# A change to a kernel

A Trainium2 kernel in raw Bass. Each change is traced through the code before it is run; then its result is given, and at the end why.

## The inputs

From the reference program:

~~~python
kernel_name = 'mk_seq_preln_d4_jaxref_r8_e7dad8'
~~~

The reference program's inputs, by name, type and shape:

~~~text
L0_attn_x: float32 [1, 2048, 128]
L0_attn_decay_logit: float32 [128]
L0_attn_W: float32 [128, 128]
L0_attn_b: float32 [128]
L0_attn_conv_w: float32 [128, 1, 5]
L0_attn_conv_b: float32 [128]
L0_ffn_gate_w: float32 [16, 128]
L0_ffn_w1: float32 [16, 128, 64]
L0_ffn_w3: float32 [16, 128, 64]
L0_ffn_w2: float32 [16, 64, 128]
L1_attn_W_qkv: float32 [128, 384]
L1_attn_ln_gamma: float32 [8]
L1_attn_ln_beta: float32 [8]
L1_attn_W_proj: float32 [128, 128]
L1_attn_b_proj: float32 [128]
L1_ffn_gate_w: float32 [16, 128]
L1_ffn_w_gate: float32 [16, 128, 64]
L1_ffn_w_up: float32 [16, 128, 64]
L1_ffn_w_down: float32 [16, 64, 128]
L1_ffn_ws_gate: float32 [128, 64]
L1_ffn_ws_up: float32 [128, 64]
L1_ffn_ws_down: float32 [64, 128]
L2_attn_W_qkva: float32 [384, 128]
L2_attn_gamma: float32 [128]
L2_ffn_Wg: float32 [128, 8]
L2_ffn_bg: float32 [8]
L2_ffn_W1: float32 [8, 128, 256]
L2_ffn_b1: float32 [8, 256]
L2_ffn_W2: float32 [8, 256, 128]
L2_ffn_b2: float32 [8, 128]
L3_attn_proj_mat: float32 [8, 128]
L3_attn_wq: float32 [128, 128]
L3_attn_bq: float32 [128]
L3_attn_wk: float32 [128, 128]
L3_attn_bk: float32 [128]
L3_attn_wv: float32 [128, 128]
L3_attn_bv: float32 [128]
L3_attn_wo: float32 [128, 128]
L3_attn_bo: float32 [128]
L3_attn_ln1_g: float32 [128]
L3_attn_ln1_b: float32 [128]
L3_attn_w1: float32 [128, 512]
L3_attn_b1: float32 [512]
L3_attn_w2: float32 [512, 128]
L3_attn_b2: float32 [128]
L3_attn_ln2_g: float32 [128]
L3_attn_ln2_b: float32 [128]
L3_ffn_W1: float32 [128, 512]
L3_ffn_b1: float32 [512]
L3_ffn_W2: float32 [512, 128]
L3_ffn_b2: float32 [128]
~~~

## The kernel

This version passes the check below. Parts that the changes do not touch are left out, as marked.

~~~python
from contextlib import ExitStack
import numpy as np
import concourse.bass as bass
from concourse import mybir
F32 = mybir.dt.float32
F32R = mybir.dt.float32r
U32 = mybir.dt.uint32
ALU = mybir.AluOpType
ACT = mybir.ActivationFunctionType
AX = mybir.AxisListType
P = 128
T = 2048
CH = 512
NC = T // CH
TL = CH // P
NH, HD = 16, 8
WIN = 64
TAPS = 5
# ... lines 19 to 22 left out
SPLIT = [
    ("gate0", 128), ("w1_0", 1024), ("w3_0", 1024), ("w2_0", 1024),
    ("wv1", 128), ("wproj", 128),
    ("gate1", 128), ("wg1", 1152), ("wu1", 1152), ("wd1", 1152),
    ("wqkva", 384),
    ("gate2", 128), ("w1_2", 2048), ("w2_2", 2048), ("b2_2", 128),
    ("wq3", 512), ("wk3", 512), ("wv3", 128), ("wo3", 128),
    ("w1_3", 512), ("w2_3", 512), ("fw1", 512), ("fw2", 512),
]
# ... lines 32 to 38 stand in the diff
]
MADE = [("wt0s", 128), ("taps", TAPS * 128), ("wqk1c", 256)]
def places(table, at=0):
    out = {}
    for name, n in table:
# ... lines 44 to 46 left out
SPLIT_AT, _end = places([s_ for s_ in SPLIT if s_[0] in (
    "gate0", "wv1", "wproj", "gate1", "wqkva", "gate2", "b2_2", "w2_2")] + MADE)
# ... lines 49 to 78 left out
PIECES = pieces()
READY_AT = {name: i + 1 for i, p in enumerate(PIECES) for name in p[2]}
# ... lines 81 to 103 left out
def build(nc, x_in, w_split, w_exact, w_raw, out):
    with ExitStack() as ctx:
        def sb(name, shape, dt=F32):
            return ctx.enter_context(nc.sbuf_tensor(name, shape, dt))
        def bank(name):
            return ctx.enter_context(nc.psum_tensor(name, [P, CH], F32))
        def sem(name):
            return ctx.enter_context(nc.semaphore(name))
        X = sb("X", [P, NC * TL, P])
        Z = sb("Z", [P, NC * TL, P])
        PAD = TAPS // 2
        XH = sb("XH", [P, T + 2 * PAD], F32R)
        XL = sb("XL", [P, T + 2 * PAD], F32R)
# ... lines 117 to 121 left out
        XN = sb("XN", [P, TL, P])
# ... lines 123 to 125 left out
        S0 = sb("S0", [P, T])
        B = sb("B", [P, 12, CH])
        buf = [B[:, i, :] for i in range(12)]
        rbuf = [sb(f"rbuf{i}", [P, CH], F32R) for i in range(4)]
        VB = sb("VB", [P, TL, NH // 2, 2, 2, HD + 1])
        KVT = sb("KVT", [P, 2, 4, P])
# ... lines 132 to 134 left out
        VEC = sb("VEC", [P, 32])
        G = [bank("gate_bank0"), bank("gate_bank1")]
        U = [bank("up_bank0"), bank("up_bank1")]
        SP = bank("spread_bank")
        Y = bank("y_bank")
        TN = bank("norm_bank")
        R = bank("route_bank")
# ... lines 142 to 158 left out
        RE = cut(TL * NH)
        RM = cut(TL * NH)
        RS_ = cut(TL * NH)
        EQ = cut(TL * NH * 4)
        SC2 = cut(TL * NH * 2)
        amax = cut(16)
        orec = cut(NH)
        wmean = cut(32)
# ... lines 167 to 174 stand in the diff
        epsv = VEC[:, 15:16]
        zero = VEC[:, 16:17]
        def raw(name, a=0, n=None):
            o, w = RAW_AT[name]
            return WR[:, o + a:o + a + (w - a if n is None else n)]
        ident = raw("ident")
# ... lines 181 to 183 left out
        piece_ready = sem("piece_ready")
        consts_ready = sem("consts_ready")
        decay_ready = sem("decay_ready")
        made_ready = sem("made_ready")
# ... lines 188 to 198 left out
        xl_ready = sem("xl_ready")
# ... lines 200 to 210 left out
        y_full = sem("y_full")
# ... lines 212 to 219 left out
        h_ready = sem("h_ready")
        hh_ready = sem("hh_ready")
        hl_ready = sem("hl_ready")
        down_done = sem("down_done")
        s_ready = sem("s_ready")
# ... lines 225 to 237 stand in the diff
        qk_ready = sem("qk_ready")
        s_full = sem("scores_full")
        s_read = sem("scores_read")
        p_ready = sem("probs_ready")
        p_turned = sem("probs_turned")
        pt_ready = sem("probs_t_ready")
        o_full = sem("o_full")
        o_read = sem("o_read")
        a_turned = sem("a_turned")
        a32_ready = sem("a32_ready")
        ah_ready = sem("ah_ready")
        al_ready = sem("al_ready")
# ... lines 250 to 260 left out
        m_ready_dve = sem("rounded_ready_dve")
        r_ready = sem("rest_ready")
        ab_ready = sem("abs_ready")
        cos_ready = sem("cos_ready")
        sin_ready = sem("sin_ready")
# ... lines 266 to 271 stand in the diff
            def __init__(self, eng, s):
                self.eng, self.s, self.n = eng, s, 0
            def __call__(self, ins):
                self.n += 1
                ins.then_inc(self.s, 1)
                self.eng.wait_ge(self.s, self.n)
        def chunk(ap2, c, pad=0):
            return ap2[:, bass.ds(c * CH + pad, CH)]
# ... lines 280 to 283 left out
        def count(stage, c):
            return NC * stage + c
        def wh(name, a=0, n=P):
            o = SPLIT_AT[name][0] + a
            return WH[:, o:o + n], WL[:, o:o + n]
# ... lines 289 to 291 left out
        def front_dve(v, chain, n, c, pos):
            m = count(n, c)
            src = front_source(n)
# ... lines 295 to 302 left out
            if pos == 0:
                if n == 0:
                    v.wait_ge(x_loaded[c], 16)
                else:
                    v.wait_ge(res_done, count(n - 1, c) + 1)
                read_stats(lambda j: src[:, c * TL + j, :], True)
            if pos == 1:
# ... lines 310 to 312 left out
                dst = (lambda j: Z[:, c * TL + j, :]) if n == 6 else (lambda j: XN[:, j, :])
# ... lines 314 to 332 left out
            if pos == 3:
                v.wait_ge(x32_ready, m + 1)
                nc.vector.tensor_copy(chunk(XH, c, PAD), X32[:, :]).then_inc(xh_ready, 1)
                v.wait_ge(xh_ready, m + 1)
                nc.vector.tensor_tensor(chunk(XL, c, PAD), X32[:, :], chunk(XH, c, PAD).bitcast(F32),
                                        ALU.subtract).then_inc(xl_ready, 1)
# ... lines 339 to 341 left out
            E, K = f.experts, f.topk
# ... lines 343 to 351 left out
            if pos == 5 and n != 3:
                v.wait_ge(logits_tok, r + 1)
                chain(nc.vector.tensor_reduce(rmax[:, :], Rv, AX.X, ALU.max))
                nc.vector.tensor_tensor(re, Rv, bcast(rmax[:, :].unsqueeze(2), [P, TL, E]),
                                        ALU.subtract).then_inc(shifted, 1)
# ... lines 357 to 399 left out
        def front_act(a, chain, n, c, pos):
# ... lines 401 to 408 left out
            if pos == 2:
# ... lines 410 to 414 left out
                elif n in (6, 7):
                    g_, b_ = ("g1_3", "e1_3") if n == 6 else ("g2_3", "e2_3")
# ... lines 417 to 423 left out
            E = f.experts
            r = f.router0 + c
            if pos == 4:
                a.wait_ge(logits_t, r + 1)
                bias = raw("bg2")[0:E, :] if n == 5 else zero[0:E, :]
# ... lines 429 to 445 left out
        def front_pe(pe, n, c, pos):
# ... lines 447 to 460 left out
            E = f.experts
# ... lines 462 to 481 left out
        def mm3(dst, w, x, start, stop):
            nc.tensor.matmul(dst, w[0], x[0], start=start, stop=False)
            nc.tensor.matmul(dst, w[0], x[1], start=False, stop=False)
            return nc.tensor.matmul(dst, w[1], x[0], start=False, stop=stop)
# ... lines 486 to 507 left out
        def y_bank_free(pe, t, c):
            if count(t, c):
                pe.wait_ge(yt_ready, count(t, c))
# ... lines 511 to 515 left out
        AO = [buf[0], buf[1]]
        MO = [buf[2], buf[3]]
        HO = [buf[4], buf[5], buf[6]]
        def body_start(eng, t, c):
            if count(t, c):
                eng.wait_ge(yt_ready, count(t, c))
        def count_y(t, c):
            return {0: 0, 2: NC, 6: 2 * NC}[t] + c
# ... lines 524 to 537 left out
        def ffn_pe(pe, f, c, hook):
# ... lines 539 to 548 left out
            def up(c, b):
                n = block_no(f, c, b)
                xs = (chunk(XH, c, PAD), chunk(XL, c, PAD))
                if in_stage(f, c, b, 2):
                    pe.wait_ge(act_done, n - 1)
                mm3(G[n % 2][:, :], wh(f.up, b * P), xs, True, True).then_inc(first_full, 1)
                if f.gate:
                    if in_stage(f, c, b, 2):
                        pe.wait_ge(mul_done, n - 1)
                    mm3(U[n % 2][:, :], wh(f.gate, b * P), xs, True, True).then_inc(second_full, 1)
# ... lines 559 to 588 left out
        def ffn_act(a, chain, f, c, hook):
            if c == 0:
                body_start(a, f.tail, 0)
            def act(c, b):
# ... lines 593 to 596 left out
                if f.gate:
                    nc.scalar.activation(AO[n % 2], G[n % 2][:, :], ACT.Silu).then_inc(act_done, 1)
                else:
                    bias = {"ffn2": "b1_2", "ffn3": "b1_3", "ffn4": "fb1"}[f.key]
                    nc.scalar.activation(AO[n % 2], G[n % 2][:, :], ACT.Relu, bias=raw(bias, b, 1))\
                        .then_inc(act_done, 1)
            def high(c, b):
# ... lines 604 to 607 left out
                nc.scalar.activation(rbuf[n % 2][:, :], HO[n % 3], ACT.Copy).then_inc(hh_ready, 1)
            def result(c):
                yt_free(a, f.tail, c)
                a.wait_ge(down_done, block_no(f, c, f.blocks - 1) + 1)
                bias = {"ffn3": raw("b2_3"), "ffn4": raw("fb2")}.get(f.key, zero)
                nc.scalar.activation(YT[:, :], Y[:, :], ACT.Identity, bias=bias).then_inc(yt_ready, 1)
# ... lines 614 to 623 left out
        def ffn_dve(v, chain, f, c, hook):
            if c == 0:
                body_start(v, f.tail, 0)
            def gate(c, b):
# ... lines 628 to 632 left out
                nc.vector.tensor_tensor(MO[n % 2], AO[n % 2], U[n % 2][:, :], ALU.mult).then_inc(mul_done, 1)
            def weigh(c, b):
                n = block_no(f, c, b)
                v.wait_ge(mul_done if f.gate else act_done, n + 1)
                if in_stage(f, c, b, 3):
                    v.wait_ge(hl_ready, n - 2)
                src = MO[n % 2] if f.gate else AO[n % 2]
                if b == f.plain_block:
                    nc.vector.tensor_copy(HO[n % 3], src).then_inc(h_ready, 1)
                else:
                    v.wait_ge(spread_full, f.spread0 + f.spread * c + b // f.spread_every + 1)
                    nc.vector.tensor_tensor(HO[n % 3], src, SP[:, :], ALU.mult).then_inc(h_ready, 1)
            def split(c, b):
# ... lines 646 to 649 left out
                nc.vector.tensor_copy(rbuf[n % 2][:, :], AO[n % 2]).then_inc(hh_ready, 1)
# ... lines 651 to 661 left out
        def low(e_, eng, f, n):
            eng.wait_ge(hh_ready, n + 1)
            e_.tensor_tensor(rbuf[2 + n % 2][:, :], AO[n % 2] if f.dense else HO[n % 3],
                             rbuf[n % 2][:, :].bitcast(F32), ALU.subtract).then_inc(hl_ready, 1)
# ... lines 666 to 671 left out
        def stage0_pe(pe, c, hook):
            if c == 0:
                pe.wait_ge(made_ready, 1)
                pe.wait_ge(xl_ready, NC)
            y_bank_free(pe, 0, c)
            for k in range(TAPS):
                mm3(Y[:, :], wh("taps", k * P), (chunk(XH, c, k), chunk(XL, c, k)), k == 0, False)
            pe.wait_ge(s_low, c + 1)
            mm3(Y[:, :], wh("wt0s"), (rbuf[0][:, :], rbuf[1][:, :]), False, True).then_inc(y_full, 1)
        def stage0_act(a, chain, c, hook):
            yt_free(a, 0, c)
            a.wait_ge(y_full, c + 1)
            nc.scalar.activation(YT[:, :], Y[:, :], ACT.Identity, bias=bias0).then_inc(yt_ready, 1)
        def stage0_dve(v, chain, c, hook):
            if c:
                v.wait_ge(y_full, c)
            nc.vector.tensor_copy(rbuf[0][:, :], chunk(S0, c)).then_inc(s_high, 1)
            v.wait_ge(s_high, c + 1)
# ... lines 690 to 861 stand in the diff
                    i = nc.vector.reciprocal(orec[rows, :].rearrange("p (q h) -> p q h", h=2),
                                             O[rows, :, w, :, HD])
                chain(i)
                for w in range(2):
# ... lines 866 to 896 stand in the diff
            xs = (chunk(XH, c, PAD), chunk(XL, c, PAD))
            pe.wait_ge(piece_ready, READY_AT["wqkva"])
            pe.wait_ge(xl_ready, count(4, c) + 1)
            mm3(U[0][:, :], wh("wqkva", 2 * P), xs, True, True).then_inc(scan_in, 1)
            mm3(G[1][:, :], wh("wqkva", P), xs, True, True).then_inc(scan_in, 1)
            mm3(G[0][:, :], wh("wqkva", 0), xs, True, True).then_inc(scan_in, 1)
        def scan_act(a, chain, c, hook):
            body_start(a, 4, c)
            a.wait_ge(scan_in, 3 * c + 1)
            nc.scalar.activation(buf[0], U[0][:, :], ACT.Sigmoid).then_inc(sig_ready, 1)
        def scan_dve(v, chain, c, hook):
            body_start(v, 4, c)
            v.wait_ge(sig_ready, c + 1)
            v.wait_ge(scan_in, 3 * c + 2)
            chain(nc.vector.tensor_tensor_scan(buf[1], buf[0], G[1][:, :], 0.0 if c == 0 else carry,
                                               ALU.mult, ALU.add))
# ... lines 913 to 915 left out
            nc.vector.tensor_tensor(YT[:, :], buf[1], G[0][:, :], ALU.mult).then_inc(yt_ready, 1)
# ... lines 917 to 933 left out
        KS = [FL.rearrange("p (g t) -> p g t", g=4),
# ... lines 935 to 939 left out
        def lin_proj_pe(pe, cp, s_):
            c = cp % NC
            xs = (chunk(XH, c, PAD), chunk(XL, c, PAD))
            k = proj_no(cp, s_)
            if s_ == 0:
                pe.wait_ge(xl_ready, count(6, c) + 1)
# ... lines 946 to 949 left out
            if s_ == VSTEP:
                mm3(PB[:, :], wh("wv3"), xs, True, True).then_inc(proj_full, 1)
            else:
                mm3(PB[:, :], wh("wk3" if cp < NC else "wq3", s_ * P), xs, True, True).then_inc(proj_full, 1)
# ... lines 954 to 959 left out
        def lin_turn_act(a, cp):
# ... lines 961 to 964 left out
            nc.scalar.activation(V4[:, cp % 2, :], PB[:, :], ACT.Copy).then_inc(v4_ready, 1)
        def lin_proj_act(a, cp, s_):
            k = proj_no(cp, s_)
            a.wait_ge(proj_full, k + 1)
            if s_ == VSTEP:
                if cp >= 1:
                    a.wait_ge(vt_turned, cp)
                nc.scalar.activation(VT3[:, :], PB[:, :], ACT.Identity, bias=raw("bv")).then_inc(proj_sb, 1)
# ... lines 973 to 975 left out
            nc.scalar.activation(P32[s_ % 2], PB[:, :], ACT.Identity,
                                 bias=raw("bk4" if cp < NC else "bq4", s_, 1)).then_inc(proj_sb, 1)
        def lin_split(g, cp, s_):
# ... lines 979 to 983 left out
            dst, lo = KS[cp % 2][:, s_, :], slice(P // 2, P)
            nc.gpsimd.tensor_scalar(dst, P32[s_ % 2], 1.0, 0.0, ALU.mult, ALU.add).then_inc(ks_high, 1)
# ... lines 986 to 989 left out
        def lin_phases(pe, q):
# ... lines 991 to 996 left out
            if cp < NC:
                i_, g_ = n // 4, n % 4
# ... lines 999 to 1001 left out
            else:
                g_, j = n // 4, n % 4
                nc.tensor.matmul(TB[q % AHEAD][:, :], WM[:, j, :], KS[cp % 2][:, g_, :],
                                 start=True, stop=True).then_inc(t_full, 1)
        def lin_use(pe, q):
            cp, n = q // UL, q % UL
            if cp < NC:
                i_, g_ = n // 4, n % 4
                rows = slice(32 * g_, 32 * g_ + 32)
# ... lines 1011 to 1020 left out
            else:
                c, g_, j = cp - NC, n // 4, n % 4
                rows = slice(32 * g_, 32 * g_ + 32)
# ... lines 1024 to 1038 left out
        def lin_round_act(a, q):
            if q < UALL and rounds_on_act(q):
# ... lines 1041 to 1043 left out
                nc.scalar.activation(MB[q % 2], TB[q % AHEAD][:, :], ACT.Identity, bias=roundv).then_inc(m_ready, 1)
        def lin_round_dve(v, q):
            if q < UALL and not rounds_on_act(q):
# ... lines 1047 to 1049 left out
                nc.vector.tensor_scalar(MB[q % 2], TB[q % AHEAD][:, :], ROUND, None, ALU.add).then_inc(m_ready_dve, 1)
# ... lines 1051 to 1071 left out
        def lin_trig(a, q):
# ... lines 1073 to 1075 left out
            nc.scalar.activation(CS[q % 2], AB[q % 2], ACT.Sin, scale=-TURN, bias=half_pi).then_inc(cos_ready, 1)
            nc.scalar.activation(SN[q % 2], RB[q % 2], ACT.Sin, scale=-TURN).then_inc(sin_ready, 1)
        def lin_rest(v, chain, q):
# ... lines 1079 to 1081 left out
            nc.vector.scalar_tensor_tensor(RB[q % 2], MB[q % 2], ROUND, TB[q % AHEAD][:, :],
                                           ALU.subtract, ALU.subtract).then_inc(r_ready, 1)
# ... lines 1084 to 1093 left out
        def lin_pe(pe, cp, hook):
            if cp == 0:
                body_start(pe, 6, 0)
                pe.wait_ge(piece_ready, READY_AT["wo3"])
# ... lines 1098 to 1127 left out
        def lin_act(a, cp, hook):
            if cp == 0:
                body_start(a, 6, 0)
                a.wait_ge(piece_ready, len(PIECES))
# ... lines 1132 to 1152 left out
                    project_act(a, cp - NC - 1)
                lin_hooks(n, hook, 6)
            if cp == 2 * NC - 1:
                output_act(a, NC - 1)
                project_act(a, NC - 1)
# ... lines 1158 to 1163 stand in the diff
                    lin_round_dve(v, 0)
# ... lines 1165 to 1170 stand in the diff
                            i = nc.vector.tensor_copy(at_(KVT[:, s_, j, :]), at_(TURNED[s_][:, j * P:(j + 1) * P]))
                    i.then_inc(kv_ready, 1)
                if n == 2 and cp > NC:
                    project_dve(v, cp - NC - 1)
                lin_hooks(n, hook, 7 if cp > NC else 2)
            if cp == 2 * NC - 1:
                project_dve(v, NC - 1)
        def output_act(a, c):
# ... lines 1179 to 1181 left out
            else:
                a.wait_ge(al_ready, NC + c)
            nc.scalar.activation(A32[:, :], OB[c % 2][:, :], ACT.Copy).then_inc(oq_read, 1)
        def project_pe(pe, c):
            y_bank_free(pe, 6, c)
            pe.wait_ge(al_ready, NC + c + 1)
            mm3(Y[:, :], wh("wo3"), (rbuf[0][:, :], rbuf[1][:, :]), True, True).then_inc(y_full, 1)
        def project_act(a, c):
            yt_free(a, 6, c)
            a.wait_ge(y_full, count_y(6, c) + 1)
            nc.scalar.activation(YT[:, :], Y[:, :], ACT.Identity, bias=raw("bo")).then_inc(yt_ready, 1)
        def project_dve(v, c):
            v.wait_ge(oq_read, c + 1)
            if c:
                v.wait_ge(y_full, count_y(6, c))
            nc.vector.tensor_copy(rbuf[0][:, :], A32[:, :]).then_inc(ah_ready, 1)
            v.wait_ge(ah_ready, NC + c + 1)
            nc.vector.tensor_tensor(rbuf[1][:, :], A32[:, :], rbuf[0][:, :].bitcast(F32), ALU.subtract)\
                .then_inc(al_ready, 1)
        roundv = VEC[:, 17:18]
        STAGES_ = [
# ... lines 1203 to 1205 left out
        def slots():
            tails = []
            for s_, (body, t, n) in enumerate(STAGES_):
                for c in range(NC):
# ... lines 1210 to 1214 left out
                    else:
                        nxt = STAGES_[s_ + 1][2] if s_ + 1 < len(STAGES_) else None
# ... lines 1217 to 1228 left out
                def hook(pos):
                    if pos == -1:
                        if tail:
                            do_tail(*tail)
                    elif front:
                        do_front(*front, pos)
# ... lines 1235 to 1246 left out
        def _(sp):
# ... lines 1248 to 1252 left out
            for i, (_, kind, _, _, col, n) in enumerate(PIECES):
                if i >= STAGES:
                    sp.wait_ge(piece_ready, i - STAGES + 1)
                src = w_split if kind == "split" else w_exact
                sp.dma_start(STG[:, i % STAGES, 0:n], src[:, col:col + n]).then_inc(piece_loaded[i % STAGES], 16)
            for c in range(NC):
                sp.wait_ge(res_done, count(8, c) + 1)
# ... lines 1260 to 1263 left out
        def _(g):
            chain = Chain(g, pool_chain)
            state = [0]
            def work(limit):
# ... lines 1268 to 1273 left out
                if PIECES[i][0] == 2:
                    g.wait_ge(yt_ready, count(1, 3) + 1)
                if PIECES[i][0] == 3:
                    g.wait_ge(yt_ready, count(3, 3) + 1)
                s_ = STG[:, i % STAGES, 0:n]
                if kind == "exact":
                    nc.gpsimd.tensor_scalar(WE[:, at_:at_ + n], s_, 1.0, 0.0, ALU.mult, ALU.add)\
                        .then_inc(piece_ready, 1)
                else:
                    hi = WH[:, at_:at_ + n]
                    chain(nc.gpsimd.tensor_scalar(hi, s_, 1.0, 0.0, ALU.mult, ALU.add))
                    nc.gpsimd.tensor_tensor(WL[:, at_:at_ + n], s_, hi.bitcast(F32), ALU.subtract)\
                        .then_inc(piece_ready, 1)
# ... lines 1287 to 1294 left out
                def hook(pos):
                    if pos >= 0 and front:
                        front_pool(g, chain, *front, pos)
# ... lines 1298 to 1313 left out
        def _(a):
            chain = Chain(a, act_chain)
            a.wait_ge(raw_loaded, 16)
            nc.scalar.activation(a_dec, raw("decay"), ACT.Sigmoid).then_inc(decay_ready, 1)
            a.wait_ge(consts_ready, 1)
            for c in range(NC):
                for pos in range(8):
                    front_act(a, chain, 0, c, pos)
            walk(1, a, chain, lambda n, c, pos: front_act(a, chain, n, c, pos), lambda t, c: None)
        @block.vector
        def _(v):
# ... lines 1325 to 1331 stand in the diff
                nc.vector.memset(t_[:, 0:PAD].bitcast(F32), 0.0)
                chain(nc.vector.memset(t_[:, T + PAD:T + 2 * PAD].bitcast(F32), 0.0))
            for s_ in range(2):
                nc.vector.memset(VB[64 * s_:64 * s_ + 64, :, :, :, s_, HD].rearrange("p i q w -> p (i q) w"), 1.0)
# ... lines 1336 to 1343 stand in the diff
            wm = WM[:, :, :].rearrange("p j m -> p (j m)")
            chain(nc.vector.tensor_copy(wm, WM32))
            for r_ in (32, 96):
                i = nc.vector.tensor_tensor(wm[r_:r_ + 32, :], WM32[r_:r_ + 32, :], wm[r_:r_ + 32, :].bitcast(F32),
                                            ALU.subtract)
            i.then_inc(phase_weights, 1)
            nc.vector.tensor_scalar(gam2, raw("gamma2"), float(np.sqrt(P)), None, ALU.mult)
            nc.vector.tensor_tensor(bias0, raw("b0"), raw("convb"), ALU.add).then_inc(consts_ready, 1)
            made = B[:, 0:2, :].rearrange("p a b -> p (a b)")
            for k in range(TAPS):
                nc.vector.tensor_scalar(made[:, P * (1 + k):P * (2 + k)], ident, raw("convw", k, 1), None, ALU.mult)
            w3 = raw("wqk1").rearrange("p (g d) -> p g d", d=HD)
            chain(nc.vector.tensor_reduce(wmean[:, :], w3, AX.X, ALU.add))
            chain(nc.vector.tensor_scalar(wmean[:, :], wmean[:, :], 1.0 / HD, None, ALU.mult))
            nc.vector.tensor_tensor(made[:, P * 6:P * 8].rearrange("p (g d) -> p g d", d=HD), w3,
                                    bcast(wmean[:, :].unsqueeze(2), [P, 32, HD]), ALU.subtract)
# ... lines 1360 to 1364 left out
            nc.vector.tensor_tensor(WL[:, o:o + 2 * CH], made, WH[:, o:o + 2 * CH].bitcast(F32), ALU.subtract)\
                .then_inc(made_ready, 1)
# ... lines 1367 to 1382 left out
def kernel(**inputs):
# ... lines 1384 to 1386 left out
    def rows(a):
# ... lines 1388 to 1397 left out
    def four_times(a):
        return np.tile(a.reshape(-1, 4, 1, P // 4), (1, 1, 4, 1)).reshape(-1, 4 * P)
    qkv = f["L1_attn_W_qkv"]
    z64 = np.zeros((P, 64), np.float32)
    w = {
# ... lines 1403 to 1411 left out
        "b2_2": rows(np.tile(np.stack([f["L2_ffn_b2"], np.zeros_like(f["L2_ffn_b2"])], axis=1).reshape(NH, P), (2, 1))),
        "wq3": four_times(f["L3_attn_wq"]), "wk3": four_times(f["L3_attn_wk"]), "wv3": f["L3_attn_wv"], "wo3": f["L3_attn_wo"],
        "w1_3": f["L3_attn_w1"], "w2_3": blocks(f["L3_attn_w2"]), "fw1": f["L3_ffn_W1"], "fw2": blocks(f["L3_ffn_W2"]),
        "wt0": f["L0_attn_W"].T, "proj": np.tile(f["L3_attn_proj_mat"], (NH, 1)),
        "decay": cols(f["L0_attn_decay_logit"]), "convw": f["L0_attn_conv_w"].reshape(P, TAPS),
        "b0": cols(f["L0_attn_b"]), "convb": cols(f["L0_attn_conv_b"]),
        "ln_g1": cols(np.tile(f["L1_attn_ln_gamma"], NH)), "ln_b1": cols(np.tile(f["L1_attn_ln_beta"], NH)),
        "bproj": cols(f["L1_attn_b_proj"]), "gamma2": cols(f["L2_attn_gamma"]),
        "bg2": rows(f["L2_ffn_bg"].reshape(-1, 1)), "b1_2": cols(f["L2_ffn_b1"].reshape(-1)),
# ... lines 1421 to 1424 left out
        "b2_3": cols(f["L3_attn_b2"]), "fb1": cols(f["L3_ffn_b1"]), "fb2": cols(f["L3_ffn_b2"]),
    }
    k = np.arange(P)
    w["ident"] = np.eye(P, dtype=np.float32)
    for at_, name in ((0, "q"), (NH, "k")):
# ... lines 1430 to 1435 stand in the diff
        sizes = dict(table)
        for n in names:
            assert w[n].shape == (P, sizes[n]), (n, w[n].shape, sizes[n])
        return np.ascontiguousarray(np.concatenate([w[n] for n in names], axis=1))
    order = [n for g in GROUPS for n in g]
    arrays = {
        "in_x": np.ascontiguousarray(f["L0_attn_x"].reshape(T, P)),
# ... lines 1443 to 1453 left out
~~~

## The check

Each version is built for the chip and then run in the instruction-level simulator with its race detector on. The run must end, and the outputs must be finite and agree with the reference within bounds. A version can fail by a data race, a semaphore race, a deadlock, NaN or inf, wrong values, a read of memory that it has not written, or a refusal by the build. The simulator fills memory that was never written with NaN and refuses most reads of bytes that still belong to an earlier tile.

## Change 1, to the kernel above

~~~diff
--- before.py
+++ after.py
@@ -32,7 +32,7 @@
 EXACT = [("sel16", 1024)]
 RAW = [
     ("ident", 128), ("wt0", 128), ("mean_q", 32), ("mean_k", 32), ("spread_q", 128), ("spread_k", 128), ("wqk1", 256), ("proj", 128), ("iota", 16),
-    ("head_of_4", 4), ("decay", 1), ("convw", TAPS), ("b0", 1), ("convb", 1), ("ln_g1", 1),
+    ("head_of_4", 4), ("head_mask", NH), ("decay", 1), ("convw", TAPS), ("b0", 1), ("convb", 1), ("ln_g1", 1),
     ("ln_b1", 1), ("bproj", 1), ("gamma2", 1), ("bg2", 1), ("b1_2", 16), ("bq4", 4), ("bk4", 4),
     ("bv", 1), ("bo", 1), ("g1_3", 1), ("e1_3", 1), ("g2_3", 1), ("e2_3", 1), ("b1_3", 4),
     ("b2_3", 1), ("fb1", 4), ("fb2", 1),
@@ -167,8 +167,6 @@
         sq_scratch = cut(P)
         mhalf = VEC[:, 0:1]
         a_dec, one_minus_a, bias0 = VEC[:, 1:2], VEC[:, 2:3], VEC[:, 3:4]
-        gm = [VEC[:, 4 + j:5 + j] for j in range(4)]
-        bm = [VEC[:, 8 + j:9 + j] for j in range(4)]
         gam2 = VEC[:, 12:13]
         half_pi = VEC[:, 13:14]
         carry = VEC[:, 14:15]
@@ -225,13 +223,13 @@
         s_high = sem("s_high")
         s_low = sem("s_low")
         qkv_full = sem("qkv_full")
-        squares = sem("squares")
         v_copied = sem("v_copied")
         v_turned = sem("v_turned")
         v_placed = sem("v_placed")
         var_full = sem("var_full")
         var_read = sem("var_read")
         rstd_qk = sem("rstd_qk")
+        masked = [sem("masked_dve"), sem("masked_pool")]
         rstd_full = sem("rstd_full")
         centred = sem("centred")
         qk_read = sem("qk_read")
@@ -266,6 +264,7 @@
         unit_used = sem("unit_used")
         kvf_ready = sem("kvf_ready")
         kv_turned = sem("kv_turned")
+        kvt_cleared = sem("kvt_cleared")
         kv_ready = sem("kv_ready")
         oq_read = sem("oq_read")
         class Chain:
@@ -690,172 +689,252 @@
             nc.vector.tensor_tensor(rbuf[1][:, :], chunk(S0, c), rbuf[0][:, :].bitcast(F32), ALU.subtract)\
                 .then_inc(s_low, 1)
         UN = 2 * TL
-        rows_done = sem("rows_done")
+        NU = NC * UN
+        HU = NH // 2
         GR = 2 * NH
-        sqq, sqk, qn, kn, QN, qc, kc = (buf[i_] for i_ in (0, 1, 0, 1, 2, 4, 5))
-        sdev, rstd = buf[3][0:GR, :], buf[6][0:GR, :]
-        KM = [buf[6 + j] for j in range(4)]
-        VTD = B[:, 10:12, :].rearrange("p a b -> p (a b)").rearrange("p (w s t) -> p w s t", s=2, t=WIN)
-        PRB = [buf[0], buf[1]]
-        PT = [buf[3], buf[4]]
-        AT = buf[5]
-        HU = NH // 2
+        QN = [S0[:, 0:CH], S0[:, CH:2 * CH]]
+        KN = [S0[:, 2 * CH:3 * CH], S0[:, 3 * CH:4 * CH]]
+        Zf = Z[:, :, :].rearrange("p a b -> p (a b)")
+        AT = [Zf[:, 0:CH], Zf[:, CH:2 * CH]]
+        qc, kc = Zf[:, 2 * CH:3 * CH], Zf[:, 3 * CH:4 * CH]
+        KM = [B[:, 4 * k_:4 * k_ + 4, :].rearrange("p a b -> p (a b)").rearrange("p (h t) -> p h t", h=NH)
+              for k_ in range(2)]
+        PRB = [buf[8], buf[9]]
+        PT = [buf[10], buf[11]]
+        WK = sb("WK", [P, 3, CH])
+        sqq, sqk = WK[:, 0, :], WK[:, 1, :]
+        sdev, rstd = WK[0:GR, 2, :], WK[0:GR, 0, :]
+        A32w = WK[:, 2, :]
+        VTD = KVT[:, :, :, :].rearrange("p s j m -> p (s j m)").rearrange("p (w s t) -> p w s t", s=2, t=WIN)
+        def attn_prepare_pe(pe, c, step):
+            xs = (chunk(XH, c, PAD), chunk(XL, c, PAD))
+            if step == 0:
+                pe.wait_ge(xl_ready, count(2, c) + 1)
+                if c:
+                    pe.wait_ge(v_placed, 2 * c)
+                mm3(R[:, :], wh("wqk1c", P), xs, True, True).then_inc(qkv_full, 1)
+            if step == 1:
+                y_bank_free(pe, 2, c - 1 if c else 0)
+                mm3(Y[:, :], wh("wqk1c", 0), xs, True, True).then_inc(qkv_full, 1)
+            if step == 2:
+                pe.wait_ge(centred, 2 * c + 2)
+                nc.tensor.matmul(R[0:GR, :], raw("mean_k"), sqk, start=True, stop=False)
+                nc.tensor.matmul(R[0:GR, :], raw("mean_q"), sqq, start=False, stop=True).then_inc(var_full, 1)
+                mm3(Y[:, :], wh("wv1"), xs, True, True).then_inc(qkv_full, 1)
+            if step == 3:
+                pe.wait_ge(rstd_qk, c + 1)
+                nc.tensor.matmul(R[:, :], raw("spread_k")[0:GR, :], rstd, start=True, stop=True).then_inc(rstd_full, 1)
+                pe.wait_ge(v_copied, c + 1)
+                nc.tensor.matmul(Y[:, :], raw("spread_q")[0:GR, :], rstd, start=True, stop=True).then_inc(rstd_full, 1)
+        def attn_values_pe(pe, c, half):
+            pe.wait_ge(v_copied, c + 1)
+            if half == 0:
+                pe.wait_ge(qk_read, 2 * c + 2)
+            else:
+                pe.wait_ge(v_placed, 2 * c + 1)
+            for w in range(4):
+                i = nc.tensor.transpose(R[:, w * P:(w + 1) * P],
+                                        VTD[:, 4 * half + w, :, :].rearrange("p s t -> p (s t)"), ident)
+            i.then_inc(v_turned, 1)
+        def attn_prepare_act(a, c, step):
+            if step in (0, 1):
+                src, sq, dst = ((R, sqk, kc), (Y, sqq, qc))[step]
+                a.wait_ge(qkv_full, 3 * c + 1 + step)
+                if c and step == 0:
+                    a.wait_ge(qk_ready, 2 * c)
+                nc.scalar.activation(sq, src[:, :], ACT.Square)
+                nc.scalar.activation(dst, src[:, :], ACT.Copy).then_inc(centred, 1)
+            if step == 2:
+                a.wait_ge(var_full, c + 1)
+                nc.scalar.activation(sdev, R[0:GR, :], ACT.Sqrt, bias=epsv[0:GR, :]).then_inc(var_read, 1)
+                a.wait_ge(qkv_full, 3 * c + 3)
+                if c:
+                    a.wait_ge(v_turned, 2 * c)
+                for s_ in range(2):
+                    i = nc.scalar.activation(VTD[:, :, s_, :], Y[:, :].rearrange("p (w t) -> p w t", t=WIN), ACT.Copy)
+                i.then_inc(v_copied, 1)
+        def attn_values_act(a, c, half):
+            a.wait_ge(v_turned, 2 * c + half + 1)
+            if c:
+                a.wait_ge(o_full, UN * (c - 1) + 4 * half + 4)
+            src = R[:, :].rearrange("p (i w q h d) -> p i w q h d", i=2, w=2, q=HU, h=2)
+            for s_ in range(2):
+                rows = slice(64 * s_, 64 * s_ + 64)
+                for i_ in range(2):
+                    for w in range(2):
+                        i = nc.scalar.activation(VB[rows, 2 * half + i_, :, w, s_, 0:HD],
+                                                 src[rows, i_, w, :, s_, :], ACT.Copy)
+            i.then_inc(v_placed, 1)
+        def attn_prepare_dve(v, c, step):
+            if step == 2:
+                v.wait_ge(var_read, c + 1)
+                nc.vector.reciprocal(rstd, sdev).then_inc(rstd_qk, 1)
+            if step == 3:
+                for k, (bank_, x, dst) in enumerate(((R, kc, KN), (Y, qc, QN))):
+                    v.wait_ge(rstd_full, 2 * c + k + 1)
+                    v.wait_ge(centred, 2 * c + k + 1)
+                    nc.vector.tensor_tensor(x, x, bank_[:, :], ALU.mult).then_inc(qk_read, 1)
+                    v.wait_ge(qk_read, 2 * c + k + 1)
+                    if c >= 2:
+                        v.wait_ge(s_full, UN * (c - 1))
+                    nc.vector.tensor_scalar(dst[c % 2], x, raw("ln_g1"), raw("ln_b1"), ALU.mult, ALU.add)\
+                        .then_inc(qk_ready, 1)
+        def attn_mask(e_, eng, tile, u, done):
+            c, i_ = tile // TL, tile % TL
+            if tile >= NC * TL:
+                return
+            eng.wait_ge(qk_ready, 2 * c + 1)
+            if tile >= 2:
+                eng.wait_ge(s_full, 2 * (tile - 2) + 1 + u)
+            for h in range(HU * u, HU * u + HU):
+                i = e_.tensor_scalar(KM[tile % 2][:, h, :], KN[c % 2][:, i_ * P:(i_ + 1) * P],
+                                     raw("head_mask", h, 1), None, ALU.mult)
+            i.then_inc(done, 1)
         def attn_pe(pe, c, hook):
-            t = 2
-            body_start(pe, t, c)
-            hook(-1)
-            y_bank_free(pe, t, c)
-            xs = (chunk(XH, c, PAD), chunk(XL, c, PAD))
-            if c == 0:
-                pe.wait_ge(made_ready, 1)
-                pe.wait_ge(piece_ready, READY_AT["wv1"])
-            pe.wait_ge(xl_ready, count(2, c) + 1)
-            mm3(G[0][:, :], wh("wqk1c", 0), xs, True, True).then_inc(qkv_full, 1)
-            mm3(G[1][:, :], wh("wqk1c", P), xs, True, True).then_inc(qkv_full, 1)
-            mm3(U[0][:, :], wh("wv1"), xs, True, True).then_inc(qkv_full, 1)
-            pe.wait_ge(squares, 2 * c + 1)
-            nc.tensor.matmul(U[1][0:GR, :], raw("mean_q"), sqq, start=True, stop=False)
-            pe.wait_ge(squares, 2 * c + 2)
-            nc.tensor.matmul(U[1][0:GR, :], raw("mean_k"), sqk, start=False, stop=True).then_inc(var_full, 1)
-            pe.wait_ge(v_copied, c + 1)
-            pe.wait_ge(var_read, c + 1)
-            for w in range(CH // WIN):
-                i = nc.tensor.transpose(U[w // 4][:, w % 4 * P:(w % 4 + 1) * P],
-                                        VTD[:, w, :, :].rearrange("p s t -> p (s t)"), ident)
-            i.then_inc(v_turned, 1)
-            pe.wait_ge(rstd_qk, c + 1)
-            nc.tensor.matmul(SP[:, :], raw("spread_q")[0:GR, :], rstd, start=True, stop=True).then_inc(rstd_full, 1)
-            nc.tensor.matmul(Y[:, :], raw("spread_k")[0:GR, :], rstd, start=True, stop=True).then_inc(rstd_full, 1)
-            def scores(n):
-                i_, u = n // 2, n % 2
-                if n == 0:
-                    pe.wait_ge(qk_ready, c + 1)
-                if n >= 2:
-                    pe.wait_ge(s_read, c * UN + n - 1)
-                for hl in range(HU):
-                    h = HU * u + hl
-                    g_, j = h // 4, h % 4
-                    if hl == 4:
-                        i.then_inc(rows_done, 1)
-                        pe.wait_ge(rows_done, c * UN + n + 1)
-                    for w in range(2):
-                        tok = slice(i_ * P + w * WIN, i_ * P + (w + 1) * WIN)
-                        i = nc.tensor.matmul(G[u][w * WIN:(w + 1) * WIN, hl * WIN:(hl + 1) * WIN],
-                                             QN[32 * g_:32 * g_ + 32, tok], KM[j][32 * g_:32 * g_ + 32, tok],
-                                             start=True, stop=True)
+            def scores(N):
+                if N >= NU:
+                    return
+                tile, u = N // 2, N % 2
+                c_, i_ = tile // TL, tile % TL
+                pe.wait_ge(masked[u], tile + 1)
+                if N % UN == 0:
+                    pe.wait_ge(qk_ready, 2 * c_ + 2)
+                if N >= 2:
+                    pe.wait_ge(s_read, N - 1)
+                for w in range(2):
+                    tok = slice(i_ * P + w * WIN, i_ * P + (w + 1) * WIN)
+                    i = nc.tensor.matmul(G[u][w * WIN:(w + 1) * WIN, :], QN[c_ % 2][:, tok],
+                                         KM[tile % 2][:, HU * u:HU * u + HU, w * WIN:(w + 1) * WIN],
+                                         start=True, stop=True)
                 i.then_inc(s_full, 1)
-            def turn(n):
-                u = n % 2
-                pe.wait_ge(p_ready, c * UN + n + 1)
-                if n == 0:
-                    pe.wait_ge(v_placed, c + 1)
-                if n >= 2:
-                    pe.wait_ge(pt_ready, c * UN + n - 1)
+            def turn(N):
+                u = N % 2
+                pe.wait_ge(p_ready, N + 1)
+                if N >= 2:
+                    pe.wait_ge(pt_ready, N - 1)
                 for q in range(4):
                     i = nc.tensor.transpose(U[u][:, q * P:(q + 1) * P], PRB[u][:, q * P:(q + 1) * P], ident)
                 i.then_inc(p_turned, 1)
-            def weigh(n):
-                i_, u = n // 2, n % 2
-                pe.wait_ge(pt_ready, c * UN + n + 1)
-                if u == 0 and i_:
-                    pe.wait_ge(o_read, c * TL + i_)
+            def weigh(N):
+                tile, u = N // 2, N % 2
+                pe.wait_ge(pt_ready, N + 1)
+                if N % (UN // 2) == 0:
+                    pe.wait_ge(v_placed, N // (UN // 2) + 1)
+                if u == 0 and tile:
+                    pe.wait_ge(o_read, tile)
                 for q in range(4):
                     pr = 4 * u + q
                     i = nc.tensor.matmul(SP[:, pr * 36:(pr + 1) * 36], PT[u][:, q * P:(q + 1) * P],
-                                         VB[:, i_, pr, :, :, :].rearrange("p a b d -> p (a b d)"),
+                                         VB[:, tile % TL, pr, :, :, :].rearrange("p a b d -> p (a b d)"),
                                          start=True, stop=True)
                 i.then_inc(o_full, 1)
-            scores(0)
+            nxt = c + 1 < NC
+            if c == 0:
+                body_start(pe, 2, 0)
+                pe.wait_ge(made_ready, 1)
+                pe.wait_ge(piece_ready, READY_AT["wv1"])
+                for step in range(4):
+                    attn_prepare_pe(pe, 0, step)
+                attn_values_pe(pe, 0, 0)
+                scores(0)
             for n in range(UN):
-                if n + 1 < UN:
-                    scores(n + 1)
-                turn(n)
-                if n:
-                    weigh(n - 1)
-                hook(n)
-            weigh(UN - 1)
-            attn_project_pe(pe, c)
+                N = c * UN + n
+                if n == 6 and nxt:
+                    attn_prepare_pe(pe, c + 1, 3)
+                scores(N + 1)
+                turn(N)
+                if N:
+                    weigh(N - 1)
+                if n == 0:
+                    attn_values_pe(pe, c, 1)
+                    if c == 0:
+                        hook(-1)
+                if n == 1 and c:
+                    attn_turn_pe(pe, c - 1)
+                if n == 2 and c:
+                    attn_project_pe(pe, c - 1)
+                attn_hooks(n, c, hook, 3)
+                if n in (3, 4, 5) and nxt:
+                    attn_prepare_pe(pe, c + 1, n - 3)
+                if n == 7 and nxt:
+                    attn_values_pe(pe, c + 1, 0)
+            if not nxt:
+                weigh(NU - 1)
+                attn_turn_pe(pe, c)
+                attn_project_pe(pe, c)
+        def attn_hooks(n, c, hook, tail_at):
+            if n == tail_at and c:
+                hook(-1)
+            for pos in {2: (2, 3), 3: ()}.get(n, (n,)):
+                hook(pos)
+        def attn_turn_pe(pe, c):
+            pe.wait_ge(o_read, (c + 1) * TL)
+            if c + 1 < NC:
+                pe.wait_ge(qk_read, 2 * c + 4)
+            for j in range(TL):
+                i = nc.tensor.transpose(Y[:, j * P:(j + 1) * P], AT[c % 2][:, j * P:(j + 1) * P], ident)
+            i.then_inc(a_turned, 1)
         def attn_project_pe(pe, c):
-            pe.wait_ge(o_read, (c + 1) * TL)
-            pe.wait_ge(s_read, (c + 1) * UN)
-            for j in range(TL):
-                i = nc.tensor.transpose(G[0][:, j * P:(j + 1) * P], AT[:, j * P:(j + 1) * P], ident)
-            i.then_inc(a_turned, 1)
             pe.wait_ge(piece_ready, READY_AT["wproj"])
-            y_bank_free(pe, 2, c)
             pe.wait_ge(al_ready, c + 1)
             mm3(Y[:, :], wh("wproj"), (rbuf[0][:, :], rbuf[1][:, :]), True, True).then_inc(y_full, 1)
+        def attn_out_act(a, c):
+            a.wait_ge(a_turned, c + 1)
+            if c:
+                a.wait_ge(al_ready, c)
+            nc.scalar.activation(A32w, Y[:, :], ACT.Copy).then_inc(a32_ready, 1)
         def attn_project_act(a, c):
-            a.wait_ge(a_turned, c + 1)
-            nc.scalar.activation(buf[11], G[0][:, :], ACT.Copy).then_inc(a32_ready, 1)
             yt_free(a, 2, c)
             a.wait_ge(y_full, count_y(2, c) + 1)
             nc.scalar.activation(YT[:, :], Y[:, :], ACT.Identity, bias=raw("bproj")).then_inc(yt_ready, 1)
         def attn_project_dve(v, c):
             v.wait_ge(a32_ready, c + 1)
-            nc.vector.tensor_copy(rbuf[0][:, :], buf[11]).then_inc(ah_ready, 1)
+            if c:
+                v.wait_ge(y_full, count_y(2, c))
+            nc.vector.tensor_copy(rbuf[0][:, :], A32w).then_inc(ah_ready, 1)
             v.wait_ge(ah_ready, c + 1)
-            nc.vector.tensor_tensor(rbuf[1][:, :], buf[11], rbuf[0][:, :].bitcast(F32), ALU.subtract)\
+            nc.vector.tensor_tensor(rbuf[1][:, :], A32w, rbuf[0][:, :].bitcast(F32), ALU.subtract)\
                 .then_inc(al_ready, 1)
         def attn_act(a, chain, c, hook):
-            body_start(a, 2, c)
-            a.wait_ge(qkv_full, 3 * c + 1)
-            nc.scalar.activation(sqq, G[0][:, :], ACT.Square).then_inc(squares, 1)
-            nc.scalar.activation(qc, G[0][:, :], ACT.Copy)
-            a.wait_ge(qkv_full, 3 * c + 2)
-            nc.scalar.activation(sqk, G[1][:, :], ACT.Square).then_inc(squares, 1)
-            nc.scalar.activation(kc, G[1][:, :], ACT.Copy).then_inc(centred, 1)
-            a.wait_ge(qkv_full, 3 * c + 3)
-            for s_ in range(2):
-                i = nc.scalar.activation(VTD[:, :, s_, :], U[0][:, :].rearrange("p (w t) -> p w t", t=WIN), ACT.Copy)
-            i.then_inc(v_copied, 1)
-            a.wait_ge(var_full, c + 1)
-            nc.scalar.activation(sdev, U[1][0:GR, :], ACT.Sqrt, bias=epsv[0:GR, :]).then_inc(var_read, 1)
-            a.wait_ge(v_turned, c + 1)
-            for b_ in range(2):
-                src = U[b_][:, :].rearrange("p (i w q h d) -> p i w q h d", i=2, w=2, q=HU, h=2)
-                for s_ in range(2):
-                    rows = slice(64 * s_, 64 * s_ + 64)
-                    for i_ in range(2):
-                        for w in range(2):
-                            i = nc.scalar.activation(VB[rows, 2 * b_ + i_, :, w, s_, 0:HD],
-                                                     src[rows, i_, w, :, s_, :], ACT.Copy)
-            i.then_inc(v_placed, 1)
-            def probs(n):
-                a.wait_ge(sub_done, c * UN + n + 1)
-                nc.scalar.activation(PRB[n % 2], PRB[n % 2], ACT.Exp).then_inc(p_ready, 1)
-            def evac(n):
-                a.wait_ge(p_turned, c * UN + n + 1)
-                if n >= 2:
-                    a.wait_ge(o_full, c * UN + n - 1)
-                nc.scalar.activation(PT[n % 2], U[n % 2][:, :], ACT.Copy).then_inc(pt_ready, 1)
-            probs(0)
+            nxt = c + 1 < NC
+            def probs(N):
+                a.wait_ge(s_read, N + 1)
+                nc.scalar.activation(PRB[N % 2], PRB[N % 2], ACT.Exp).then_inc(p_ready, 1)
+            def evac(N):
+                a.wait_ge(p_turned, N + 1)
+                if N >= 2:
+                    a.wait_ge(o_full, N - 1)
+                nc.scalar.activation(PT[N % 2], U[N % 2][:, :], ACT.Copy).then_inc(pt_ready, 1)
+            if c == 0:
+                body_start(a, 2, 0)
+                for step in range(3):
+                    attn_prepare_act(a, 0, step)
+                attn_values_act(a, 0, 0)
             for n in range(UN):
-                if n + 1 < UN:
-                    probs(n + 1)
-                evac(n)
-                hook(n)
-            attn_project_act(a, c)
-        sub_done = s_read
+                N = c * UN + n
+                probs(N)
+                if N:
+                    evac(N - 1)
+                if n == 1:
+                    attn_values_act(a, c, 1)
+                if n == 1 and c:
+                    attn_out_act(a, c - 1)
+                if n == 3 and c:
+                    attn_project_act(a, c - 1)
+                attn_hooks(n, c, hook, 3)
+                if n in (3, 4, 5) and nxt:
+                    attn_prepare_act(a, c + 1, n - 3)
+            if nxt:
+                attn_values_act(a, c + 1, 0)
+            else:
+                evac(NU - 1)
+                attn_out_act(a, c)
+                attn_project_act(a, c)
         def attn_dve(v, chain, c, hook):
-            body_start(v, 2, c)
-            hook(-1)
-            v.wait_ge(var_read, c + 1)
-            nc.vector.reciprocal(rstd, sdev).then_inc(rstd_qk, 1)
-            v.wait_ge(centred, c + 1)
-            v.wait_ge(rstd_full, 2 * c + 1)
-            nc.vector.tensor_tensor(qn, qc, SP[:, :], ALU.mult).then_inc(qk_read, 1)
-            v.wait_ge(qk_read, 2 * c + 1)
-            nc.vector.tensor_scalar(QN, qn, raw("ln_g1"), raw("ln_b1"), ALU.mult, ALU.add)
-            v.wait_ge(rstd_full, 2 * c + 2)
-            nc.vector.tensor_tensor(kn, kc, Y[:, :], ALU.mult).then_inc(qk_read, 1)
-            v.wait_ge(qk_read, 2 * c + 2)
-            for j in range(4):
-                i = nc.vector.tensor_scalar(KM[j], kn, gm[j], bm[j], ALU.mult, ALU.add)
-            i.then_inc(qk_ready, 1)
-            v.wait_ge(qk_ready, c + 1)
-            def finish(i_):
-                v.wait_ge(o_full, c * UN + 2 * i_ + 2)
+            nxt = c + 1 < NC
+            def finish(tile):
+                v.wait_ge(o_full, 2 * tile + 2)
+                c_, i_ = tile // TL, tile % TL
                 O = SP[:, 0:HU * 36].rearrange("p (q w h d) -> p q w h d", q=HU, w=2, h=2)
                 for w in range(2):
                     rows = slice(64 * w, 64 * w + 64)
@@ -866,31 +945,50 @@
                     rows = slice(64 * w, 64 * w + 64)
                     for h2 in range(2):
                         i = nc.vector.tensor_tensor(
-                            AT[rows, i_ * P:(i_ + 1) * P].rearrange("p (q h d) -> p q h d", h=2, d=HD)[:, :, h2, :],
+                            AT[c_ % 2][rows, i_ * P:(i_ + 1) * P].rearrange("p (q h d) -> p q h d", h=2, d=HD)[:, :, h2, :],
                             O[rows, :, w, h2, 0:HD],
                             bcast(orec[rows, :].rearrange("p (q h) -> p q h", h=2)[:, :, h2].unsqueeze(2),
                                   [64, HU, HD]), ALU.mult)
                 i.then_inc(o_read, 1)
+            if c == 0:
+                body_start(v, 2, 0)
+                for step in range(4):
+                    attn_prepare_dve(v, 0, step)
+                attn_mask(nc.vector, v, 0, 0, masked[0])
             for n in range(UN):
+                N = c * UN + n
                 u = n % 2
-                v.wait_ge(s_full, c * UN + n + 1)
+                v.wait_ge(s_full, N + 1)
                 Sv = G[u][:, :].rearrange("p (h k) -> p h k", k=WIN)
                 chain(nc.vector.tensor_reduce(amax[:, HU * u:HU * u + HU], Sv, AX.X, ALU.max))
-                if n >= 2:
-                    v.wait_ge(p_turned, c * UN + n - 1)
+                if N >= 2:
+                    v.wait_ge(p_turned, N - 1)
                 nc.vector.tensor_tensor(PRB[u].rearrange("p (h k) -> p h k", k=WIN), Sv,
                                         bcast(amax[:, HU * u:HU * u + HU].unsqueeze(2), [P, HU, WIN]), ALU.subtract)\
                     .then_inc(s_read, 1)
-                if n:
-                    hook(n - 1)
-                if u == 1 and n > 1:
-                    finish(n // 2 - 1)
-            hook(UN - 1)
-            finish(TL - 1)
-            attn_project_dve(v, c)
+                if n == 6 and nxt:
+                    attn_prepare_dve(v, c + 1, 3)
+                if u == 0:
+                    attn_mask(nc.vector, v, N // 2 + 1, 0, masked[0])
+                    if N:
+                        finish(N // 2 - 1)
+                if n == 0 and c == 0:
+                    hook(-1)
+                if n == 2 and c:
+                    attn_project_dve(v, c - 1)
+                attn_hooks(n, c, hook, 4)
+                if n == 5 and nxt:
+                    attn_prepare_dve(v, c + 1, 2)
+            if not nxt:
+                finish(NU // 2 - 1)
+                attn_project_dve(v, c)
         def attn_pool(g, chain, c, hook, work):
+            if c == 0:
+                attn_mask(nc.gpsimd, g, 0, 1, masked[1])
             for n in range(UN):
-                hook(n)
+                if n % 2 == 0:
+                    attn_mask(nc.gpsimd, g, c * TL + n // 2 + 1, 1, masked[1])
+                attn_hooks(n, c, hook, 4)
                 work()
         def scan_pe(pe, c, hook):
             body_start(pe, 4, c)
@@ -1158,6 +1256,7 @@
         def lin_dve(v, chain, cp, hook):
             if cp == 0:
                 body_start(v, 6, 0)
+                nc.vector.memset(KVT[:, :, :, :].rearrange("p s j m -> p (s j m)"), 0.0).then_inc(kvt_cleared, 1)
             for n in range(UL):
                 q = UL * cp + n
                 if q == 0:
@@ -1165,6 +1264,7 @@
                 lin_rest(v, chain, q)
                 if cp == NC and n == 1:
                     v.wait_ge(kv_turned, 1)
+                    v.wait_ge(kvt_cleared, 1)
                     for s_ in range(2):
                         for j in range(4):
                             at_ = lambda ap2: ap2.rearrange("p (g k d) -> p g k d", g=4, d=HD)[:, :, j, :]
@@ -1325,7 +1425,6 @@
             chain = Chain(v, dve_chain)
             for ap, value in ((mhalf, -0.5), (half_pi, float(np.pi / 2)), (epsv, EPS), (zero, 0.0), (roundv, ROUND)):
                 nc.vector.memset(ap, value)
-            nc.vector.memset(KVT[:, :, :, :].rearrange("p s j m -> p (s j m)"), 0.0)
             WM32 = buf[11]
             nc.vector.memset(VB[:, :, :, :, :, :].rearrange("p i q w h d -> p (i q w h d)"), 0.0)
             for t_ in (XH, XL):
@@ -1336,8 +1435,6 @@
             v.wait_ge(raw_loaded, 16)
             for j in range(4):
                 mask = raw("head_of_4", j, 1)
-                nc.vector.tensor_scalar(gm[j], raw("ln_g1"), mask, None, ALU.mult)
-                nc.vector.tensor_scalar(bm[j], raw("ln_b1"), mask, None, ALU.mult)
                 i = nc.vector.tensor_scalar(WM32[:, j * P:(j + 1) * P], raw("proj"), mask,
                                             1.0 / (float(np.sqrt(HD)) * 2.0 * float(np.pi)), ALU.mult, ALU.mult)
             chain(i)
@@ -1430,6 +1527,7 @@
         w["mean_" + name] = (k[:, None] // HD + at_ == k[None, :2 * NH]).astype(np.float32) / HD
         w["spread_" + name] = rows((k[:2 * NH, None] == k[None, :] // HD + at_).astype(np.float32))
     w["iota"] = np.tile(np.arange(16, dtype=np.float32), (P, 1))
+    w["head_mask"] = (k[:, None] // HD == np.arange(NH)[None, :]).astype(np.float32)
     w["head_of_4"] = (k[:, None] // HD % 4 == np.arange(4)[None, :]).astype(np.float32)
     w["sel16"] = rows(((k[:2 * NH, None] % NH) == np.arange(8 * P)[None, :] // (P // 2)).astype(np.float32))
     def pack(names, table):
~~~

### Trace

**Step 1. Hunks in order.**
- RAW gains `("head_mask", NH)`, 16 columns.
- `gm`/`bm` views of VEC are dropped.
- `squares` is dropped; `masked` (two semaphores) and `kvt_cleared` are added.
- The attention body is rewritten. `QN`/`KN` move to S0. `AT`, `qc`, `kc` move to Z. `KM` takes buf 0–7, `PRB` 8–9, `PT` 10–11. WK is new, `VTD` lies on KVT, and `rows_done` goes. Banks: R and Y for preparation, G scores, U turns, SP output.
- `finish` writes `AT[c_ % 2]`; the vector and Pool loops are new.
- The KVT memset moves from startup into `lin_dve`, with a wait before the copies.
- The startup `gm`/`bm` writes go; `w["head_mask"]` is made.

**Step 2. Shapes and operands.** `head_mask` is (128,1)//8 == (1,16), so (128,16), which matches NH in `pack`. Each KM is 4×512 = 2048 = 16×128. VTD needs 8·2·64 = 1024, and KVT has 2·4·128 = 1024. A score matmul has 128×64 stationary, 128×8×64 moving and 64×512 output: 512 fp32, one bank. w = 0 and 1 write partitions 0–63 and 64–127, different quadrants, so one start cannot clear the other's bits (the Trainium skill's PSUM page makes the zero region bank × written quadrants). The moving operand is 3-D against a 2-D output. Element counts agree; whether the builder compares ranks is not printed. Pool's masks touch SBUF only. WK adds 6 KiB, and the space total cannot be formed.

**Step 3. Is the mathematics kept?** Old KM was kn·gm+bm with the mask folded in, contracted over a 32-row group. New KN = kn·ln_g1+ln_b1, then times the mask of head h, contracted over 128 rows. Rows outside the head give zero, so the sums agree. Step 0 takes `wh("wqk1c", P)`, the key half, into R, and Act pairs `(R, sqk, kc)`; Y pairs with q. `mean_k` goes with sqk and `spread_k` with R. Consistent.

**Step 4. First preparation, c=0.** PE sends qkv_full 1 and 2, then waits `centred` 2. Act gives both after square and copy. PE writes var_full 1, then wv1 into Y; Act's copy out of Y was covered by centred. Act makes sdev, var_read 1, waits qkv_full 3, and gives v_copied 1. DVE gives rstd_qk 1. PE step 3 overwrites R (sdev's read precedes rstd_qk) and Y (v_copied). DVE waits rstd_full 1 and centred 1 for kc, then 2 and 2 for qc. qk_read and qk_ready reach 2. PE then turns values into R after qk_read 2. No cycle.

**Step 5. WK overlaps.** rstd lies on sqq: DVE writes it after var_read, hence after PE read sqq. sdev and `A32w` share WK row 2. In body c, Act writes A32w(c−1) at n=1 and sdev(c+1) at n=5. Between them `attn_project_act` at n=3 waits y_full, which PE gives only after al_ready, so DVE has finished with A32w. Conversely A32w(c) is written in body c+1 after a_turned, which waits qk_read 2c+4, long after the reciprocal. Both directions close.

**Step 6. Main loop.** Body 0:
- n=0: scores(1) needs masked[1] ≥ 1, from Pool's tile 0. turn(0) needs p_ready 1, from Act after s_read 1.
- n=1: scores(2) needs masked[0] ≥ 2, which DVE issued at n=0. weigh(0) needs pt_ready 1, from Act's `evac(0)` at n=1, and v_placed 1.
- n=2: DVE `finish(0)` waits o_full 2, from weigh(1) at PE n=2. That needs pt_ready 2, and Act's `evac(1)` follows probs(2), whose s_read 3 DVE issues before finish.
- n=6: PE step 3 stands before scores(7) and waits rstd_qk 2. DVE issues it at n=5 after var_read 2; Act at n=5 answers PE's n=5 var_full. DVE n=5 needs s_full 6, from PE n=4. No circle.
- n=7: scores(8) needs masked[0] ≥ 5 (DVE n=6, tile 4), qk_ready 4, s_read 7: all issued.

In body 3, scores(32) returns, masks for tile 16 return, and weigh(31) runs after `evac(31)`.

**Step 7. Reuse of KM and KN.** Tile 4, u=0 overwrites tile 2's half after s_full 2·2+1 = 5, which is scores(4), the right one. For u=1 it is 6. KN of chunk 2 overwrites chunk 0 after s_full 8. Those scores followed both masked counters, so Pool's and DVE's KN reads are ordered too.

**Step 8. R and Y in later bodies.** Step 0 for c+1 waits v_placed 2(c+1), covering Act's n=1 read. Step 1 for c+1 waits yt_ready 8+c, which is chunk c−1's projection read of Y. `attn_turn_pe(c)` waits qk_read 2c+4. For c=3 that wait is skipped. Y was last read by `attn_project_act(2)` at Act n=3, and PE's later turn(28) waits p_ready 29 from the same FIFO engine behind it. Closed.

**Step 9. VB, VTD, AT.** Act's half 1 of chunk c waits o_full 8c, weigh(8c−1), issued at PE n=0 before the transposes. Half 0 of c+1 waits o_full 8c+4. VTD is rewritten after v_turned 2(c+1). AT[c%2] is rewritten in body c+2, after DVE took a32_ready of chunk c in body c+1.

**Step 10. The moved tails.** For c>0 PE runs hook(-1) at n=3, after fronts 0–3, and DVE at n=4. Could the tail's bank meet Act's front read at n=2? PE passes turn at n=3 only after p_ready from Act's n=3, behind that read. YT is ready, since Act projects at n=3 before its hooks and PE's projection was at n=2. A wait inside `front_pe` or `do_tail` that assumed the old order would stand in left-out lines; nothing printed shows one. `lin_hooks` also takes a tail position.

**Step 11. Pool.** Attention now needs Pool, whose `work` can wait `yt_ready` 16 for group 3. Its limit is left out. The number of `work()` calls per body is unchanged at eight.

**Step 12. KVT and old storage.** `lin_dve` clears KVT after body_start of stage 6, long after VTD's last read, and waits kvt_cleared before the DVE copies. S0's printed reads are stage 0's; Z's printed write is front 6. VTD is written in full, both s, before PE reads it. The buf reuse starts after qk_ready 1, behind yt_ready 8.

**Step 13. Weighing.** No printed line shows a fault. Remaining risks are the matmul's operand rank, the hidden guards of the shared norm bank, and space. The riskiest new access is A32w/sdev on one WK row, closed by `pe.wait_ge(al_ready, c + 1)` before the y_full that Act awaits. The forecast is a pass.

Verdict before the run: it passes the check (chance of passing: 71 in 100).

### Result

The version passed the check.

## Why change 1 passed

A near version deadlocked:

~~~text
DeadlockException: Deadlock detected!
simulate(): machine quiescent with 16 timeline(s) still parked — deadlock:
  Core 0: DVE waits for ACT, ACT waits for DVE.
  Core 0: DVE is stuck at I-4186 (Reciprocal, kernel.py:771): var_read (Sem157) is 1 and must be >= 2. ACT I-1397 (Activation, kernel.py:749) would add 1, but comes 4 instructions after I-1392, where ACT is stuck; 2 more instructions would add to it.
  Core 0: ACT is stuck at I-1392 (Activation, kernel.py:902): scores_read (Sem166) is 6 and must be >= 7. DVE I-4191 (TensorTensor, kernel.py:966) would add 1, but comes 3 instructions after I-4186, where DVE is stuck; 25 more instructions would add to it.
[cut]
~~~

From that version to this one:

~~~diff
--- before.py
+++ after.py
@@ -923,6 +923,6 @@
                     attn_project_act(a, c - 1)
                 attn_hooks(n, c, hook, 3)
-                if n in (4, 5, 6) and nxt:
-                    attn_prepare_act(a, c + 1, n - 4)
+                if n in (3, 4, 5) and nxt:
+                    attn_prepare_act(a, c + 1, n - 3)
             if nxt:
                 attn_values_act(a, c + 1, 0)
~~~

The near version broke in the loops over `n`, where PE, Act and DVE each prepare the next chunk between their parts of the current one.

The passing line is `if n in (3, 4, 5) and nxt:` with `n - 3`. In body 0 Act reaches step 2 at n=5, after `probs(5)`, which waits s_read 6. DVE issues that s_read at n=5 before `attn_prepare_dve(v, c + 1, 2)` waits var_read 2. PE answers too: its step 2 at n=5 needs centred 4, which Act's step 1 gives at n=4. So the var_read comes.

The near version ran Act's step 2 at n=6. Act then first had to pass `probs(6)`, `a.wait_ge(s_read, N + 1)`, needing 7. DVE issues the seventh s_read at n=6, but stands at n=5 in `reciprocal(rstd, sdev)`. The message names this pair: DVE at I-4186 with var_read 1 of 2, Act at I-1392 with scores_read 6 of 7, and each increment behind the other's stuck instruction.

The deciding rule comes from the code and the message: each engine's stream stops at an unmet wait, so an increment later in that stream cannot be issued.

On a chip. No chip run of this version is shown, and a pass in the simulator leaves that open.

The trace in hindsight. The forecast was right. Step 6 decided it: "DVE issues it at n=5 after var_read 2; Act at n=5 answers PE's n=5 var_full" is the pairing that the near version breaks. It leaves out that the s_read for which Act waits at n=5 is 6, which DVE has already issued by then, but its conclusion holds.

Recounted: masked[0] 5 at DVE n=6, s_full 5 and 6 for tile 4, o_full 8c and 8c+4, and p_ready 29 at n=4 of body 3.

Step 10's norm-bank guards and Step 11's Pool limit rest on left-out lines. The pass settles for the simulator the doubts Step 13 left open: operand rank, space and those guards. Step 13 ranked the shared WK row riskiest, whereas the near failure lay in the slot numbers.

To carry over. When a change interleaves next-chunk preparation into loops on several engines, write each engine's slot for every step and check that, of the waiting engine's increments, the producer's slot needs only those issued before that wait.
